# A change to a kernel

A Trainium2 kernel in raw Bass. Each change is traced through the code before it is run; then its result is given, and at the end why.

## The inputs

From the reference program:

~~~python
kernel_name = 'mk_adj_preln_d4_adj_r2_8f47ef'
~~~

The reference program's inputs, by name, type and shape:

~~~text
x: float32 [16, 512, 128]
adj: float32 [512, 512]
L0_gnn_W1: float32 [256, 128]
L0_gnn_b1: float32 [256]
L0_gnn_g1: float32 [256]
L0_gnn_be1: float32 [256]
L0_gnn_W2: float32 [128, 256]
L0_gnn_b2: float32 [128]
L0_gnn_g2: float32 [128]
L0_gnn_be2: float32 [128]
L1_gnn_Wg0: float32 [128, 128]
L1_gnn_bg0: float32 [128]
L1_gnn_Wg1: float32 [128, 128]
L1_gnn_bg1: float32 [128]
L1_gnn_Wih: float32 [4, 512, 128]
L1_gnn_Whh: float32 [4, 512, 128]
L1_gnn_bih: float32 [4, 512]
L1_gnn_bhh: float32 [4, 512]
L2_gnn_alpha_train: float32 [512]
L2_gnn_w: float32 [128, 128]
L2_gnn_d: float32 [128]
L2_gnn_fc_in_w: float32 [128, 128]
L2_gnn_fc_in_b: float32 [128]
L3_gnn_W1: float32 [128, 256]
L3_gnn_W2: float32 [256, 512]
L3_gnn_W3: float32 [512, 128]
~~~

## The kernel

This version passes the check below. Parts that the changes do not touch are left out, as marked.

~~~python
import numpy as np
def graph_stack_kernel(nc, d):
    import concourse.bass as bass
    from concourse import mybir
    from concourse.alu_op_type import AluOpType as ALU
    from contextlib import ExitStack, contextmanager
    from math import comb
    ACT = mybir.ActivationFunctionType
    AX = mybir.AxisListType
    f32, f32r = mybir.dt.float32, mybir.dt.float32r
    B, N, D = d["x"].shape
    P = 128
    NT = N // P
    C1 = d["L0_gnn_W1"].shape[0] // P
# ... lines 15 to 22 left out
    QUADS = B // 4
# ... lines 24 to 34 left out
    def as_f32(ap):
        return ap.bitcast(f32)
    def products(out, w, m, first, last):
        nc.tensor.matmul(out, w[0], m[0], start=first, stop=False)
        nc.tensor.matmul(out, w[0], m[1], start=False, stop=False)
        return nc.tensor.matmul(out, w[1], m[0], start=False, stop=last)
    with ExitStack() as top:
        def sb(ctx, name, shape, dt=f32, side=None):
            return ctx.enter_context(nc.sbuf_tensor(name, shape, dt, side=side))
        def sb2(ctx, name, shape, side=None):
            return sb(ctx, name + "_hi", shape, f32r, side), sb(ctx, name + "_lo", shape, f32r, side)
        in_stage = []
        windows = [sorted(nc.free_semaphores)[38 * n:38 * (n + 1)] for n in range(4)]
        def sem(ctx, name):
            in_stage.append(nc.alloc_semaphore(name=name, num=windows[0][len(in_stage)]))
            return in_stage[-1]
# ... lines 51 to 57 left out
        bank = [top.enter_context(nc.psum_tensor(f"bank{i}", [P, 512], f32)) for i in range(8)]
# ... lines 59 to 75 left out
        def col(name, i=0):
            a, n = rows[name]
            return vec[:, a + i:a + i + 1]
# ... lines 79 to 82 left out
        def wait_apart(eng, semaphore, value):
            eng.wait_ge(semaphore, value)
            for engine, passed in s_passed:
                if engine is eng:
                    eng.sem_inc(passed, 1)
# ... lines 88 to 107 left out
        def ln_std(act, ln, q):
            act.wait_ge(ln.mv_ready, q + 1)
            nc.scalar.activation(std[:], mv[:, :, :, 1], ACT.Sqrt, bias=eps_col[:]).then_inc(ln.std_ready, 1)
# ... lines 111 to 119 left out
        def ln_apply(act, ln, s, q, of=None):
# ... lines 121 to 123 left out
            for t in range(NT):
                last = nc.scalar.activation(XN[s][:, t], X[:, bass.ds(2 * of + s, 1), t].rearrange("p a f -> p (a f)"), ACT.Relu,
                                            bias=shift[:, s, t:t + 1], scale=rstd[:, s, t:t + 1])
            last.then_inc(ln.xn_ready[s], 1)
        def ln_split(eng, ln, s, q, used=None, used_at=None):
            if used is not None:
                eng.wait_ge(used, used_at)
            wait_apart(eng, ln.xn_ready[s], q + 1)
            eng.tensor_copy(HN[s][0][:], XN[s][:]).then_inc(ln.hi_ready[s], 1)
            eng.wait_ge(ln.hi_ready[s], q + 1)
            eng.tensor_tensor(HN[s][1][:], XN[s][:], as_f32(HN[s][0][:]), ALU.subtract).then_inc(ln.ready[s], 1)
# ... lines 135 to 138 left out
        def ln_first_stats(dve, ln):
            for s in range(2):
                dve.sem_inc(ln.ready[s], 1)
# ... lines 142 to 145 left out
        def ln_taken(eng, ln):
            if eng is nc.vector:
                counts = ((ln.stats_ready, 1), (ln.mv_ready, 1), (ln.rstd_ready, 2))
            elif eng is nc.scalar:
# ... lines 150 to 152 left out
            for semaphore, n in counts:
                eng.sem_inc(semaphore, n)
        def ln_split_all(pool, ln, used, per=1):
            ln_taken(pool, ln)
            ln_split(pool, ln, 0, 1, used, per)
            with pool.Fori(0, PAIRS - 2) as q:
# ... lines 159 to 161 left out
        def all_pairs(eng, pair):
            pair(0, True, 3)
            with eng.Fori(0, PAIRS - 4) as j:
# ... lines 165 to 167 left out
        def aggregate(out, h, matT):
            for m in range(NT):
                last = products(out, (h[0][:, m], h[1][:, m]), (matT[0][:, m], matT[1][:, m]), m == 0, m == NT - 1)
            return last
        lstm = top.enter_context(ExitStack())
        w_n = sb(lstm, "w_n", [P, D])
        fc_n = sb(lstm, "fc_n", [P, D])
        WihT = sb2(lstm, "WihT", [P, SKIPS, GATES * D])
        WhhT = sb2(lstm, "WhhT", [P, SKIPS - 1, GATES * D])
        l1 = lstm.enter_context(ExitStack())
# ... lines 178 to 188 stand in the diff
        bn = sb(l0, "bn", [P, C1 + 1, 2])
        bn_std = sb(l0, "bn_std", [P, C1 + 1])
        bn_rstd = sb(l0, "bn_rstd", [P, C1 + 1])
        bn_scale = sb(l0, "bn_scale", [P, C1 + 1])
        bn_shift = sb(l0, "bn_shift", [P, C1 + 1])
        l0a = l0.enter_context(ExitStack())
        AhT = sb2(l0a, "AhT", [P, NT, N])
        with stage() as c:
            A = H1[:, 0, 0:NT]
            wih = H1[:, 0, 4:4 + SKIPS].rearrange("p l (g k) -> p l g k", g=GATES)
            whh = H1[:, 0, 8:8 + SKIPS].rearrange("p l (g k) -> p l g k", g=GATES)
            vrows = sb(c, "vrows", [NVEC, P])
            bg0_row = sb(c, "bg0_row", [1, D])
            w1n = sb(c, "w1n", [P, C1, D])
            w2n = sb(c, "w2n", [P, C1 * P])
            wgn = sb(c, "wgn", [P, 2, D])
# ... lines 205 to 223 left out
            s_hi = sem(c, "weight_hi_ready")
            s_lo = sem(c, "weight_lo_ready")
            s_wg = sem(c, "gcn_weights_hi_ready")
# ... lines 227 to 234 left out
            s_AhT = sem(c, "scaled_adj_transposed")
            s_Ahhi = sem(c, "AhT_hi_ready")
            s_bc = sem(c, "broadcasts_ready")
# ... lines 238 to 244 stand in the diff
            block = c.enter_context(nc.Block())
            @block.sync
            def _(sp):
                def load_x(q):
                    return sp.dma_start(X[:, 4 * q:4 * q + 4], d["x"][4 * q:4 * q + 4].rearrange("b (t p) f -> p b t f", p=P))
                sp.dma_start(A, d["adj"].rearrange("(t p) n -> p t n", p=P)).then_inc(s_A, 16)
                load_x(0).then_inc(s_x0, 16)
                srcs = {"bih": d["L1_gnn_bih"], "bhh": d["L1_gnn_bhh"]}
                for name in ("bih", "bhh"):
                    a, n = rows[name]
                    sp.dma_start(vrows[a:a + n, :], srcs[name].rearrange("l (g p) -> (l g) p", p=P)).then_inc(s_vec, 16)
                for name, key in (("b1", "L0_gnn_b1"), ("g1", "L0_gnn_g1"), ("be1", "L0_gnn_be1"), ("b2", "L0_gnn_b2"),
                                  ("g2", "L0_gnn_g2"), ("be2", "L0_gnn_be2"), ("bg1", "L1_gnn_bg1"),
                                  ("d", "L2_gnn_d"), ("fcb", "L2_gnn_fc_in_b")):
                    a, n = rows[name]
                    sp.dma_start(vrows[a:a + n, :], d[key].rearrange("(r p) -> r p", p=P)).then_inc(s_vec, 16)
                sp.dma_start(wih, d["L1_gnn_Wih"].rearrange("l (g p) k -> p l g k", p=P)).then_inc(s_lw, 16)
                sp.dma_start(whh, d["L1_gnn_Whh"].rearrange("l (g p) k -> p l g k", p=P)).then_inc(s_lw, 16)
                for q in range(1, QUADS):
                    load_x(q).then_inc(s_x, 16)
                sp.dma_start(adj[:], d["adj"].rearrange("(t p) n -> p t n", p=P)).then_inc(s_x, 16)
                sp.dma_start(w_n[:], d["L2_gnn_w"]).then_inc(s_x, 16)
                sp.dma_start(fc_n[:], d["L2_gnn_fc_in_w"]).then_inc(s_x, 16)
            @block.scalar
            def _(act):
                act.dma_start(alpha_half[:], d["L2_gnn_alpha_train"].rearrange("(t p) -> p t", p=P), allow_slow_non_contiguous=True).then_inc(s_alpha, 16)
                act.dma_start(w1n[:], d["L0_gnn_W1"].rearrange("(c p) k -> p c k", p=P)).then_inc(s_w, 16)
                act.dma_start(w2n[:], d["L0_gnn_W2"]).then_inc(s_w, 16)
                act.dma_start(wgn[:, 0], d["L1_gnn_Wg0"]).then_inc(s_w, 16)
                act.dma_start(wgn[:, 1], d["L1_gnn_Wg1"]).then_inc(s_w, 16)
                act.dma_start(bg0_row[:], d["L1_gnn_bg0"].rearrange("(a n) -> a n", a=1)).then_inc(s_w, 16)
                act.wait_ge(s_alpha, 16)
                nc.scalar.activation(alpha_half[:], alpha_half[:], ACT.Sigmoid).then_inc(s_sig, 1)
                for u in range(NT):
                    act.wait_ge(s_AT, u + 1)
                    nc.scalar.activation(AT[0][:, u], bank[u][:], ACT.Copy).then_inc(s_AThi, 1)
# ... lines 281 to 287 stand in the diff
                    act.wait_ge(s_dinv, 1)
                    nc.scalar.activation(AhT[0][:, u], bank[u][:], ACT.Copy, scale=dinv[:, u:u + 1]).then_inc(s_Ahhi, 1)
                ln_std(act, ln, 0)
                for j, (tiles, dst) in enumerate(w_jobs):
# ... lines 292 to 298 stand in the diff
                nc.gpsimd.memset(ones[:], 1.0).then_inc(s_const, 1)
                nc.gpsimd.memset(eps_col[:], EPS).then_inc(s_const, 1)
                pool.wait_ge(s_const, 3)
                nc.gpsimd.affine_select(out=ident[:], in_=ident[:], compare_op=ALU.not_equal, fill=1.0, base=0,
                                        pattern=[[-1, P]], channel_multiplier=1).then_inc(s_const, 1)
                pool.wait_ge(s_sig, 1)
                nc.gpsimd.tensor_scalar(alpha_half[:], alpha_half[:], 0.5 * DT, None, ALU.mult).then_inc(s_sig, 1)
# ... lines 306 to 312 stand in the diff
            def _(pe):
                pe.wait_ge(s_const, 4)
                pe.wait_ge(s_A, 16)
# ... lines 316 to 320 left out
                nc.tensor.matmul(bank[4][:, 0:D], ones[0:1, :], bg0_row[:], start=True, stop=True)
# ... lines 322 to 336 left out
                for j, (tiles, dst) in enumerate(w_jobs):
                    if j == 3:
                        pe.wait_ge(s_vecs, 1)
                    if j >= W_BANKS:
                        pe.wait_ge(s_lo, j - W_BANKS + 1)
                    for i, tile in enumerate(tiles):
                        last = nc.tensor.transpose(bank[4 + j % W_BANKS][:, i * P:(i + 1) * P], tile, ident[:])
                    last.then_inc(s_tr, 1)
            @block.vector
            def _(dve):
# ... lines 347 to 349 left out
                nc.vector.tensor_reduce(rowsum[:], A, AX.X, ALU.add).then_inc(s_sum, 1)
# ... lines 351 to 354 left out
                nc.vector.tensor_reduce(diag[:], diag_blocks[:], AX.X, ALU.add).then_inc(s_sum, 1)
                for u in range(NT):
                    dve.wait_ge(s_AThi, u + 1)
                    nc.vector.tensor_reduce(colsum[:, u:u + 1], bank[u][:], AX.X, ALU.add).then_inc(s_sum, 1)
                dve.wait_ge(s_sum, 3 + NT)
                nc.vector.scalar_tensor_tensor(out=deg[:], in0=rowsum[:], scalar=1.0, in1=colsum[:],
                                               op0=ALU.add, op1=ALU.add).then_inc(s_sum, 1)
                dve.wait_ge(s_sum, 4 + NT)
                nc.vector.tensor_tensor(deg[:], deg[:], diag[:], ALU.subtract).then_inc(s_deg, 1)
                for u in range(NT):
                    dve.wait_ge(s_AThi, u + 1)
                    nc.vector.tensor_tensor(AT[1][:, u], bank[u][:], as_f32(AT[0][:, u]), ALU.subtract).then_inc(s_ATlo, 1)
                dve.wait_ge(s_dstd, 1)
                nc.vector.reciprocal(dinv[:], dstd[:]).then_inc(s_dinv, 1)
                for t in range(NT):
                    last = nc.vector.tensor_tensor(A[:, t, t * P:(t + 1) * P], A[:, t, t * P:(t + 1) * P], ident[:], ALU.add)
# ... lines 371 to 381 left out
                nc.vector.tensor_tensor(lstm_bias[:], vec[:, a:a + 4 * SKIPS], vec[:, b:b + 4 * SKIPS], ALU.add).then_inc(s_vecs, 1)
                dve.wait_ge(s_bc, 1)
                for t in range(NT):
                    last = nc.vector.tensor_scalar(bias_g0[:, t], bank[4][:, 0:D], rowsum[:, t:t + 1], None, ALU.mult)
                last.then_inc(s_bc, 1)
                nc.vector.tensor_scalar(bias_g1[:], bank[5][:], col("bg1"), None, ALU.mult).then_inc(s_bc, 1)
                for u in range(NT):
                    dve.wait_ge(s_Ahhi, u + 1)
                    nc.vector.scalar_tensor_tensor(out=AhT[1][:, u], in0=bank[u][:], scalar=dinv[:, u:u + 1],
                                                   in1=as_f32(AhT[0][:, u]), op0=ALU.mult, op1=ALU.subtract)
# ... lines 392 to 397 stand in the diff
                dve.wait_ge(s_x, 16 * (QUADS + 2))
        with stage() as c:
            AG = [sb2(c, f"AG{s}", [P, N]) for s in range(2)]
            ln = LN(c, "l0")
# ... lines 402 to 410 left out
            def _(pe):
                def agg(q, s):
                    pe.wait_ge(ln.ready[s], q + 2)
                    aggregate(bank[s][:], HN[s], AhT).then_inc(s_agg, 1)
                def pair(q, first, left):
                    for s in range(2):
                        b = 2 * q + s
                        pe.wait_ge(s_alo, b + 1)
                        for h in range(C1):
                            pe.wait_ge(s_h1, C1 * b + h + 1)
                            products(bank[2 + 2 * s + h][:], (W1T[0][:, h * P:(h + 1) * P], W1T[1][:, h * P:(h + 1) * P]),
                                     (AG[s][0][:], AG[s][1][:]), True, True).then_inc(s_w1, 1)
                        if left:
                            agg(q + 1, s)
                agg(0, 0)
                agg(0, 1)
                all_pairs(pe, pair)
            @block.scalar
            def _(act):
                def agg_hi(q, s):
                    act.wait_ge(s_agg, 2 * q + s + 1)
                    nc.scalar.activation(AG[s][0][:], bank[s][:], ACT.Copy).then_inc(s_ahi, 1)
                def h1(q, s):
                    b = 2 * q + s
                    for h in range(C1):
                        wait_apart(act, s_w1, C1 * b + h + 1)
                        out = H1[:, h, bass.ds(b, 1)].rearrange("p a n -> p (a n)")
                        nc.scalar.activation(out, bank[2 + 2 * s + h][:], ACT.Identity, bias=col("b1", h)).then_inc(s_h1, 1)
# ... lines 439 to 451 left out
                act.sem_inc(s_h1, FREE)
# ... lines 453 to 461 left out
            def _(pool):
                ln_split_all(pool, ln, s_agg)
            @block.vector
            def _(dve):
                def agg_lo(q, s):
                    dve.wait_ge(s_ahi, 2 * q + s + 1)
                    nc.vector.tensor_tensor(AG[s][1][:], bank[s][:], as_f32(AG[s][0][:]), ALU.subtract).then_inc(s_alo, 1)
                def h1_stats(q, s):
                    b = 2 * q + s
                    for h in range(C1):
                        dve.wait_ge(s_h1, FREE + C1 * b + h + 1)
                        nc.vector.bn_stats(st1[:, h, bass.ds(b, 1)].rearrange("p a k -> p (a k)"),
                                           H1[:, h, bass.ds(b, 1)].rearrange("p a n -> p (a n)"))
# ... lines 475 to 489 left out
                ln_stats(dve, ln, 2)
                agg_lo(0, 1)
                all_pairs(dve, pair)
# ... lines 493 to 510 stand in the diff
            @block.scalar
            def _(act):
                act.wait_ge(s_mv, 1)
                nc.scalar.activation(bn_std[:, 0:C1], bn[:, 0:C1, 1], ACT.Sqrt, bias=eps_col[:]).then_inc(s_std, 1)
                act.wait_ge(s_sc, 4)
# ... lines 516 to 544 stand in the diff
                    last = nc.vector.bn_aggr(bn[:, h], st1[:, h].rearrange("p b k -> p (b k)"))
                last.then_inc(s_mv, 1)
                dve.wait_ge(s_std, 1)
                nc.vector.reciprocal(bn_rstd[:, 0:C1], bn_std[:, 0:C1]).then_inc(s_sc, 1)
                dve.wait_ge(s_sc, 1)
                g, be = rows["g1"][0], rows["be1"][0]
                nc.vector.tensor_tensor(bn_scale[:, 0:C1], bn_rstd[:, 0:C1], vec[:, g:g + C1], ALU.mult).then_inc(s_sc, 1)
                dve.wait_ge(s_sc, 2)
# ... lines 553 to 600 stand in the diff
            s_mv = sem(c, "bn2_mv_ready")
            s_std = sem(c, "bn2_std_ready")
            s_sc = sem(c, "bn2_scale_ready")
            s_y = sem(c, "bn2_applied")
# ... lines 605 to 609 left out
            def _(act):
                act.wait_ge(s_mv, 1)
                nc.scalar.activation(bn_std[:, C1:C1 + 1], bn[:, C1, 1:2], ACT.Sqrt, bias=eps_col[:]).then_inc(s_std, 1)
                act.wait_ge(s_sc, 4)
                def normed(i):
                    for s in range(4):
                        b = 4 * i + s
                        wait_apart(act, s_t, b + 1)
                        nc.scalar.activation(Y2[s][:], H1[:, 0, bass.ds(b, 1)].rearrange("p a n -> p (a n)"), ACT.Identity,
                                             bias=bn_shift[:, C1:C1 + 1], scale=bn_scale[:, C1:C1 + 1]).then_inc(s_y, 1)
                with act.Fori(0, QUADS - 1) as i:
                    normed(i)
                ln_std(act, ln, 0)
                normed(QUADS - 1)
                ln_apply(act, ln, 0, 0)
                ln_apply(act, ln, 1, 0)
            @block.tensor
            def _(pe):
                pe.sem_inc(s_t, 4)
                with pe.Fori(0, QUADS) as i:
                    for s in range(4):
                        b = 4 * i + s
                        pe.wait_ge(s_y, b + 1)
                        pe.wait_ge(s_x, b + 1)
                        for t in range(NT):
                            last = nc.tensor.transpose(bank[s][:, t * P:(t + 1) * P], Y2[s][:, t * P:(t + 1) * P], ident[:])
                        last.then_inc(s_t, 1)
            @block.vector
            def _(dve):
                dve.sem_inc(s_x, 4)
                nc.vector.bn_aggr(bn[:, C1], st2[:].rearrange("p b k -> p (b k)")).then_inc(s_mv, 1)
# ... lines 641 to 643 left out
                nc.vector.tensor_tensor(bn_scale[:, C1:C1 + 1], bn_rstd[:, C1:C1 + 1], col("g2"), ALU.mult).then_inc(s_sc, 1)
# ... lines 645 to 647 left out
                nc.vector.tensor_tensor(bn_shift[:, C1:C1 + 1], col("be2"), bn_shift[:, C1:C1 + 1], ALU.subtract).then_inc(s_sc, 1)
                def add(i):
                    for s in range(4):
                        b = 4 * i + s
                        dve.wait_ge(s_t, 4 + b + 1)
                        xb = X[:, bass.ds(b, 1)].rearrange("p a t f -> p (a t f)")
                        nc.vector.tensor_tensor(xb, bank[s][:], xb, ALU.add).then_inc(s_x, 1)
                add(0)
                dve.wait_ge(s_x, 4 + 2)
                ln_first_stats(dve, ln)
                add(1)
                ln_rstd(dve, ln, 0)
                with dve.Fori(0, QUADS - 2) as i:
                    add(i + 2)
                ln_first_split(dve, ln)
        l0.close()
        l2 = top.enter_context(ExitStack())
        H = sb(l2, "H", [P, B, N], side="right")
        Z1 = sb2(l2, "Z1", [P, 4, NT, D], side="right")
        Pn = adj
        Pns = tuple(part[:].rearrange("p a t f -> p a (t f)") for part in Z1)
        with stage() as c:
# ... lines 670 to 672 left out
            AG = [sb2(c, f"AG1_{s}", [P, N]) for s in range(2)]
            T1 = [sb(c, f"T1_{s}", [P, NT, D]) for s in range(2)]
            G1 = [sb2(c, f"G1_{s}", [P, NT, D]) for s in range(2)]
            AG2 = [sb2(c, f"AG2_{s}", [P, N]) for s in range(2)]
            T2 = [sb(c, f"T2_{s}", [P, N]) for s in range(2)]
            ln = LN(c, "l1")
            s_a1 = sem(c, "l1_first_aggregated")
# ... lines 680 to 685 stand in the diff
            s_a2 = sem(c, "l1_second_aggregated")
            s_a2hi = sem(c, "l1_second_agg_hi_ready")
            s_a2lo = sem(c, "l1_second_agg_lo_ready")
            s_g1 = sem(c, "l1_wg1_done")
            s_t2 = sem(c, "l1_second_sum_ready")
# ... lines 691 to 693 left out
            def _(pe):
                def agg1(q, s):
                    pe.wait_ge(ln.ready[s], q + 2)
                    aggregate(bank[s][:], HN[s], AT).then_inc(s_a1, 1)
                def wg0(q, s):
# ... lines 699 to 713 stand in the diff
                        wg1(q - 1, 1)
                    if left:
                        agg1(q + 1, 0)
# ... lines 717 to 727 left out
            def _(act):
                def agg1_hi(q, s):
                    act.wait_ge(s_a1, 2 * q + s + 1)
                    nc.scalar.activation(AG[s][0][:], bank[s][:], ACT.Copy).then_inc(s_a1hi, 1)
                def h1_hi(q, s):
                    act.wait_ge(s_t1, 2 * q + s + 1)
                    nc.scalar.activation(G1[s][0][:], T1[s][:], ACT.Relu).then_inc(s_h1hi, 1)
                def agg2_hi(q, s):
                    act.wait_ge(s_a2, 2 * q + s + 1)
                    nc.scalar.activation(AG2[s][0][:], bank[4 + s][:], ACT.Copy).then_inc(s_a2hi, 1)
                def H_out(q, s):
                    b = 2 * q + s
                    wait_apart(act, s_t2, 2 + b + 1)
                    nc.scalar.activation(H[:, bass.ds(b, 1)].rearrange("p a n -> p (a n)"), T2[s][:], ACT.Relu).then_inc(s_H, 1)
# ... lines 742 to 760 left out
                act.sem_inc(s_H, 2)
# ... lines 762 to 772 left out
            def _(pool):
                ln_split_all(pool, ln, s_a1)
                for t in range(NT):
                    nc.gpsimd.tensor_scalar(Pn[:, t], adj[:, t], alpha_half[:, t:t + 1], None, ALU.mult).then_inc(s_Pn, 1)
                    nc.gpsimd.tensor_scalar(Pdiag[:, t], ident[:], diag_col[:, t:t + 1], None, ALU.mult).then_inc(s_Pn, 1)
                for t in range(NT):
                    blk = Pn[:, t, t * P:(t + 1) * P]
                    pool.wait_ge(s_Pn, 2 * t + 2)
                    nc.gpsimd.tensor_tensor(blk, blk, Pdiag[:, t], ALU.add).then_inc(s_Pn, 1)
                for t in range(NT):
                    pool.wait_ge(s_Pn, 2 * NT + t + 1)
                    nc.gpsimd.tensor_copy(Pns[0][:, t], Pn[:, t]).then_inc(s_Pnhi, 1)
                for t in range(NT):
                    pool.wait_ge(s_Pnhi, t + 1)
                    nc.gpsimd.tensor_tensor(Pns[1][:, t], Pn[:, t], as_f32(Pns[0][:, t]), ALU.subtract)
            @block.vector
            def _(dve):
                def agg1_lo(q, s):
# ... lines 791 to 799 stand in the diff
                                                   op0=ALU.max, op1=ALU.subtract).then_inc(s_h1lo, 1)
                def agg2_lo(q, s):
                    dve.wait_ge(s_a2hi, 2 * q + s + 1)
                    nc.vector.tensor_tensor(AG2[s][1][:], bank[4 + s][:], as_f32(AG2[s][0][:]), ALU.subtract).then_inc(s_a2lo, 1)
# ... lines 804 to 810 stand in the diff
                        t2(q - 1, 0)
                    t1(q, 0)
                    if not first:
# ... lines 814 to 826 left out
                dve.sem_inc(s_t2, 2)
# ... lines 828 to 836 left out
        class Span:
            def __init__(self, p, before):
                self.p = p
                self.W = N // p
# ... lines 841 to 857 left out
            def columns(self, h, i, t, s):
                p = self.p
                return h[:, bass.ds((2 * i + s) * self.CB, self.CB), t:t + (self.W - 1) * p + 1:p]
# ... lines 861 to 883 left out
        with stage() as c:
# ... lines 885 to 923 left out
            def _(pool):
                def split_x(w, i, t, s):
                    n = w.done(i, t)
                    hi, lo = (w.view(part) for part in slot(w, i, t, s))
# ... lines 928 to 936 left out
                    nc.gpsimd.tensor_copy(hi, x).then_inc(s_xhi[s], 1)
                    pool.wait_ge(s_xhi[s], n + 1)
                    nc.gpsimd.tensor_tensor(lo, x, as_f32(hi), ALU.subtract).then_inc(s_x[s], 1)
# ... lines 940 to 970 left out
            def _(pe):
# ... lines 972 to 986 left out
                def beside_p1(k):
# ... lines 988 to 990 left out
                    elif k == 2:
                        pe.wait_ge(s_PTlo, 3)
                        nc.tensor.transpose(bank[1][:, 0:D], w_n[:], ident[:]).then_inc(s_wt, 1)
# ... lines 994 to 1031 left out
            def _(act):
                def gate_out(w, i, t, s, n, g):
                    act.wait_ge(s_mm[s], w.gates(i, t) + n + 1)
                    out = gate_g[s] if g == G_ else bank[4 * s + g]
                    nc.scalar.activation(out[:, 0:w.CC], bank[4 * s + g][:, 0:w.CC], ACT.Tanh if g == G_ else ACT.Sigmoid,
                                         bias=lstm_bias[:, 4 * (w.p - 1) + g:4 * (w.p - 1) + g + 1]).then_inc(s_gate[s], 1)
# ... lines 1038 to 1049 left out
                for s in range(2):
                    act.sem_inc(s_gate[s], 4)
# ... lines 1052 to 1055 left out
            def _(dve):
                def new_cell(w, i, t, s):
# ... lines 1058 to 1062 left out
                    else:
# ... lines 1064 to 1068 left out
                        nc.vector.tensor_tensor(c_, i_, c_, ALU.add).then_inc(s_cell[s], 1)
# ... lines 1070 to 1074 left out
                def split_h(w, i, t, s):
                    if t < w.p - 1:
# ... lines 1077 to 1079 left out
                        nc.vector.tensor_tensor(hs[s][1][:, 0:w.CC], bank[4 * s + O_][:, 0:w.CC], as_f32(hs[s][0][:, 0:w.CC]),
                                                ALU.subtract).then_inc(s_h[s], 1)
# ... lines 1082 to 1096 left out
                def split_PT(u):
# ... lines 1098 to 1100 left out
                    nc.vector.tensor_tensor(PT[1][:, u], bank[1 + 4 * (u % 2)][:], as_f32(PT[0][:, u]), ALU.subtract).then_inc(s_PTlo, 1)
                def chain_copy(i):
                    dve.wait_ge(s_chain, i + 1)
                    n = 3 if i < STEPS else 2
                    nc.vector.tensor_copy(C[:, STEPS - i, 0:n].rearrange("p c d -> p (c d)"), fill_bank(i)[:, 0:n * D]).then_inc(s_Q, 1)
                def beside_p1(k):
                    if k < 2:
                        split_PT(2 + k)
                    elif k == 3:
                        dve.wait_ge(s_wt, 1)
                        dve.wait_ge(s_wts, 1)
                        nc.vector.tensor_copy(wT[:], bank[1][:, 0:D]).then_inc(s_wts, 1)
                        nc.vector.tensor_scalar(wTd[:], bank[1][:, 0:D], d_col[:], DT, ALU.mult, ALU.mult).then_inc(s_wts, 1)
                    elif 4 <= k <= 4 + STEPS:
                        chain_copy(k - 4)
                    elif k == 5 + STEPS:
                        nc.vector.tensor_reduce(p1[:], Pn[:], AX.X, ALU.add).then_inc(s_p1, 1)
# ... lines 1118 to 1123 left out
                nc.vector.tensor_scalar(d_col[:], col("d"), 0.0, 1.0, ALU.max, ALU.min).then_inc(s_wts, 1)
# ... lines 1125 to 1135 left out
        with stage() as c:
# ... lines 1137 to 1153 left out
            s_y = sem(c, "l2_y_done")
# ... lines 1155 to 1162 left out
            s_t1 = sem(c, "l2_z1_sum_ready")
# ... lines 1164 to 1173 left out
            def _(sp):
                sp.dma_start(adj[:], d["adj"].rearrange("(t p) n -> p t n", p=P)).then_inc(s_adj, 16)
                sp.wait_ge(s_adj, 16)
            @block.tensor
            def _(pe):
# ... lines 1179 to 1200 left out
                def y(q, s):
# ... lines 1202 to 1204 left out
                    last.then_inc(s_y, 1)
                    aggregate(bank[3 * s + 1][:], HN[s], PT).then_inc(s_y, 1)
                    aggregate(bank[3 * s + 2][:], HN[s], P2T).then_inc(s_y, 1)
                def w(q, s, begins=None):
                    b = 2 * q + s
                    pe.wait_ge(s_ylo, KB * b + KB)
                    for t in range(NT):
                        cols = slice(t * P, (t + 1) * P)
# ... lines 1213 to 1226 left out
                def quad(g, more):
# ... lines 1228 to 1236 left out
                    for t in range(NT):
                        if t >= 2:
                            pe.wait_ge(s_t1, NT * g + t - 1)
# ... lines 1240 to 1265 left out
            def _(act):
                def y_hi(q, s):
                    for k in range(KB):
                        act.wait_ge(s_y, KB * (2 * q + s) + k + 1)
                        if k == 0 and (not isinstance(q, int) or q > 0):
                            act.wait_ge(s_w, NT * (2 * q + s - 1))
                        nc.scalar.activation(Y[s][k][0][:], bank[3 * s + k][:], ACT.Copy).then_inc(s_yhi, 1)
                def z_hi(q, s, h):
                    act.wait_ge(s_we, 2 + NT * (2 * q + s) + NT)
                    nc.scalar.activation(Z[0][:, 2 * h + s], WF[:, KI - 1, 2 * h + s], ACT.Copy).then_inc(s_zhi, 1)
                def quad(g, more):
# ... lines 1277 to 1291 left out
                    for t in range(NT):
                        act.wait_ge(s_t1, NT * g + t + 1)
                        nc.scalar.activation(Z1[0][:, :, t], WF[:, 1, :, t], ACT.Copy).then_inc(s_z1hi, 1)
# ... lines 1295 to 1297 left out
                nc.scalar.activation(Ms[0][:], M_and_R[:, :, :, 0], ACT.Copy).then_inc(s_mhi, 1)
                ln_std(act, ln, 0)
                for n in range(2 * NT):
                    act.wait_ge(s_pow, n + 1)
                    m, u = power(n)
                    nc.scalar.activation(m[0][:, u], bank[POW_BANKS[n % len(POW_BANKS)]][:], ACT.Copy).then_inc(s_powhi, 1)
# ... lines 1304 to 1315 left out
            def _(pool):
                def residual(g, j):
                    pool.wait_ge(s_we, 2 + NT * (4 * g + j) + NT)
                    nc.gpsimd.tensor_tensor(WF[:, 0, j].rearrange("p t f -> p (t f)"), WF[:, 0, j].rearrange("p t f -> p (t f)"),
                                            X[:, bass.ds(4 * g + j, 1)].rearrange("p a t f -> p (a t f)"), ALU.add).then_inc(s_wx, 1)
                def quad(g, more):
                    for h in range(2):
                        q = 2 * g + h
                        ln_split(pool, ln, 1, q + 1, s_y, KB * (2 * q + 2))
                        if h == 0 or more:
                            ln_split(pool, ln, 0, q + 2, s_y, KB * (2 * q + 3))
                        residual(g, 2 * h)
                        residual(g, 2 * h + 1)
                ln_split(pool, ln, 0, 0)
                ln_split(pool, ln, 1, 0)
                ln_split(pool, ln, 0, 1, s_y, KB)
                with pool.Fori(0, QUADS - 1) as g:
                    quad(g, True)
                quad(QUADS - 1, False)
            @block.vector
            def _(dve):
                def y_lo(q, s):
                    for k in range(KB):
                        dve.wait_ge(s_yhi, KB * (2 * q + s) + k + 1)
                        nc.vector.tensor_tensor(Y[s][k][1][:], bank[3 * s + k][:], as_f32(Y[s][k][0][:]), ALU.subtract).then_inc(s_ylo, 1)
                def w_out(q, s, h):
                    j = 2 * h + s
                    for t in range(NT):
                        dve.wait_ge(s_w, NT * (2 * q + s) + t + 1)
                        nc.vector.tensor_tensor(WF[:, :, j, t], bank[6 + t % 2][:, 0:KI * D].rearrange("p (i f) -> p i f", i=KI),
                                                bias_w[:, t], ALU.add).then_inc(s_we, 1)
                def z_lo(g, j):
                    dve.wait_ge(s_zhi, 4 * g + j + 1)
                    nc.vector.tensor_tensor(Z[1][:, j], WF[:, KI - 1, j], as_f32(Z[0][:, j]), ALU.subtract).then_inc(s_z, 1)
                def quad(g, more):
# ... lines 1351 to 1367 left out
                    for t in range(NT):
                        dve.wait_ge(s_r1, NT * g + t + 1)
                        nc.vector.tensor_tensor(WF[:, 1, :, t], bank[6 + t % 2][:].rearrange("p (b f) -> p b f", b=4), WF[:, 1, :, t],
                                                ALU.add).then_inc(s_t1, 1)
                        dve.wait_ge(s_z1hi, NT * g + t + 1)
                        nc.vector.tensor_tensor(Z1[1][:, :, t], WF[:, 1, :, t], as_f32(Z1[0][:, :, t]), ALU.subtract).then_inc(s_z1, 1)
# ... lines 1374 to 1376 left out
                    for t in range(NT):
                        dve.wait_ge(s_r2, NT * g + t + 1)
                        nc.vector.tensor_tensor(X[:, bass.ds(4 * g, 4), t], bank[6 + t % 2][:].rearrange("p (b f) -> p b f", b=4),
                                                WF[:, 0, :, t], ALU.add).then_inc(s_xo, 1)
                def add_x(b):
                    dve.wait_ge(s_ht, b + 1)
                    xb = X[:, b].rearrange("p t f -> p (t f)")
                    nc.vector.tensor_tensor(xb, bank[H_BANKS[b % len(H_BANKS)]][:], xb, ALU.add).then_inc(s_hx, 1)
# ... lines 1385 to 1439 left out
        with stage() as c:
# ... lines 1441 to 1448 left out
            s_hi = sem(c, "l3_matrix_hi_ready")
            block = c.enter_context(nc.Block())
            @block.sync
            def _(sp):
                sp.dma_start(w1f[:], d["L3_gnn_W1"]).then_inc(s_w, 16)
                sp.dma_start(w2f[:], d["L3_gnn_W2"].rearrange("(t p) n -> p t n", p=P)).then_inc(s_w, 16)
                sp.dma_start(w3f[:], d["L3_gnn_W3"].rearrange("(t p) n -> p t n", p=P)).then_inc(s_w, 16)
            @block.tensor
            def _(pe):
                pe.wait_ge(s_sq, NT)
                for u in range(NT):
                    for t in range(NT):
                        last = nc.tensor.transpose(bank[u][:, t * P:(t + 1) * P], A3[:, t, u * P:(u + 1) * P], ident[:])
                    last.then_inc(s_T, 1)
            @block.gpsimd
            def _(pool):
                for t in range(NT - 1, NT):
                    nc.gpsimd.tensor_tensor(A3[:, t], adj[:, t], adj[:, t], ALU.mult).then_inc(s_sq, 1)
            @block.scalar
            def _(act):
                for u in range(NT):
                    act.wait_ge(s_T, u + 1)
                    nc.scalar.activation(WqT[0][:, u], bank[u][:], ACT.Copy).then_inc(s_hi, 1)
                act.wait_ge(s_w, 48)
                nc.scalar.activation(W1s[0][:], w1f[:], ACT.Copy).then_inc(s_whi, 1)
                nc.scalar.activation(W2s[0][:], w2f[:], ACT.Copy).then_inc(s_whi, 1)
                nc.scalar.activation(W3s[0][:], w3f[:], ACT.Copy).then_inc(s_whi, 1)
            @block.vector
            def _(dve):
                for t in range(NT - 1):
                    nc.vector.tensor_tensor(A3[:, t], adj[:, t], adj[:, t], ALU.mult).then_inc(s_sq, 1)
                for u in range(NT):
                    dve.wait_ge(s_hi, u + 1)
                    nc.vector.tensor_tensor(WqT[1][:, u], bank[u][:], as_f32(WqT[0][:, u]), ALU.subtract)
                dve.wait_ge(s_whi, 3)
                nc.vector.tensor_tensor(W1s[1][:], w1f[:], as_f32(W1s[0][:]), ALU.subtract)
                nc.vector.tensor_tensor(W2s[1][:], w2f[:], as_f32(W2s[0][:]), ALU.subtract)
                nc.vector.tensor_tensor(W3s[1][:], w3f[:], as_f32(W3s[0][:]), ALU.subtract)
        with stage() as c:
# ... lines 1488 to 1522 left out
            def _(pe):
# ... lines 1524 to 1602 left out
            def _(act):
# ... lines 1604 to 1666 left out
            def _(pool):
                ln_split_all(pool, ln, s_u1)
            @block.vector
            def _(dve):
# ... lines 1671 to 1733 left out
            def _(sp):
                with sp.Fori(0, QUADS) as g:
                    for t in range(NT):
                        sp.wait_ge(s_fo, 1 + NT * g + t + 1)
                        sp.dma_start(d["out"][bass.ds(4 * g, 4), t * P:(t + 1) * P, :].rearrange("b p f -> p b f"),
                                     X[:, bass.ds(4 * g, 4), t]).then_inc(s_out, 16)
                sp.wait_ge(s_out, 16 * NT * QUADS)
# ... lines 1741 to 1754 left out
~~~

## The check

Each version is built for the chip and then run in the instruction-level simulator with its race detector on. The run must end, and the outputs must be finite and agree with the reference within bounds. A version can fail by a data race, a semaphore race, a deadlock, NaN or inf, wrong values, a read of memory that it has not written, or a refusal by the build. The simulator fills memory that was never written with NaN and refuses most reads of bytes that still belong to an earlier tile.

## Change 1, to the kernel above

~~~diff
--- before.py
+++ after.py
@@ -178,11 +178,11 @@
         AT = sb2(l1, "AT", [P, NT, N])
         bias_g0 = sb(l1, "bias_g0", [P, NT, D])
         bias_g1 = sb(l1, "bias_g1", [P, N])
-        Wg0 = sb2(l1, "Wg0", [P, D])
+        Wg0 = sb(l1, "Wg0_hi_lo", [P, 2, D], f32r)
         Wg1 = sb2(l1, "Wg1", [P, D])
         l0 = l1.enter_context(ExitStack())
         W1T = sb2(l0, "W1T", [P, C1 * P])
-        W2T = sb2(l0, "W2T", [P, C1, D])
+        W2T = sb(l0, "W2T", [P, C1, D])
         H1 = sb(l0, "H1", [P, C1, B, N])
         st1 = sb(l0, "st1", [P, C1, B, 6])
         st2 = sb(l0, "st2", [P, B, 6])
@@ -238,7 +238,7 @@
             s_alpha = sem(c, "alpha_loaded")
             s_sig = sem(c, "alpha_sigmoid_ready")
             w_jobs = [([w1n[:, 0], w1n[:, 1]], (W1T[0][:], W1T[1][:])),
-                      ([w2n[:, 0:P], w2n[:, P:2 * P]], (W2T[0][:].rearrange("p c d -> p (c d)"), W2T[1][:].rearrange("p c d -> p (c d)")))]
+                      ([w2n[:, 0:P], w2n[:, P:2 * P]], (W2T[:, 0], None))]
             w_jobs += [([wih[:, l, g] for g in range(GATES)], (WihT[0][:, l], WihT[1][:, l])) for l in range(SKIPS)]
             w_jobs += [([whh[:, l, g] for g in range(GATES)], (WhhT[0][:, l - 1], WhhT[1][:, l - 1])) for l in range(1, SKIPS)]
             W_BANKS = 4
@@ -281,7 +281,7 @@
                 act.wait_ge(s_deg, 1)
                 nc.scalar.activation(dstd[:], deg[:], ACT.Sqrt).then_inc(s_dstd, 1)
                 act.wait_ge(s_w, 80)
-                nc.scalar.activation(Wg0[0][:], wgn[:, 0], ACT.Copy).then_inc(s_wg, 1)
+                nc.scalar.activation(Wg0[:, 0], wgn[:, 0], ACT.Copy).then_inc(s_wg, 1)
                 nc.scalar.activation(Wg1[0][:], wgn[:, 1], ACT.Copy).then_inc(s_wg, 1)
                 for u in range(NT):
                     act.wait_ge(s_AhT, u + 1)
@@ -292,7 +292,8 @@
                     if j in (2, 5):
                         ln_apply(act, ln, j // 3, 0)
                     act.wait_ge(s_tr, j + 1)
-                    nc.scalar.activation(dst[0], bank[4 + j % W_BANKS][:, 0:P * len(tiles)], ACT.Copy).then_inc(s_hi, 1)
+                    n = len(tiles) if dst[1] is not None else 1
+                    nc.scalar.activation(dst[0], bank[4 + j % W_BANKS][:, 0:P * n], ACT.Copy).then_inc(s_hi, 1)
             @block.gpsimd
             def _(pool):
                 nc.gpsimd.memset(ident[:], 0.0).then_inc(s_const, 1)
@@ -306,7 +307,7 @@
                 pool.wait_ge(s_sig, 2)
                 nc.gpsimd.tensor_scalar(diag_col[:], alpha_half[:], -1.0, 1.0 - DT, ALU.mult, ALU.add)
                 pool.wait_ge(s_wg, 2)
-                nc.gpsimd.tensor_tensor(Wg0[1][:], wgn[:, 0], as_f32(Wg0[0][:]), ALU.subtract)
+                nc.gpsimd.tensor_tensor(Wg0[:, 1], wgn[:, 0], as_f32(Wg0[:, 0]), ALU.subtract)
                 nc.gpsimd.tensor_tensor(Wg1[1][:], wgn[:, 1], as_f32(Wg1[0][:]), ALU.subtract)
                 ln_split(nc.gpsimd, ln, 0, 0)
             @block.tensor
@@ -392,6 +393,9 @@
                 ln_rstd(dve, ln, 0)
                 for j, (tiles, dst) in enumerate(w_jobs):
                     dve.wait_ge(s_hi, j + 1)
+                    if dst[1] is None:
+                        nc.vector.tensor_copy(W2T[:, 1], bank[4 + j % W_BANKS][:, P:2 * P]).then_inc(s_lo, 1)
+                        continue
                     nc.vector.tensor_tensor(dst[1], bank[4 + j % W_BANKS][:, 0:P * len(tiles)], as_f32(dst[0]),
                                             ALU.subtract).then_inc(s_lo, 1)
                 ln_split(nc.vector, ln, 1, 0)
@@ -493,18 +497,10 @@
         l0a.close()
         with stage() as c:
             Y1 = [sb(c, f"Y1_{s}", [P, C1, N]) for s in range(4)]
-            Y1s = [sb2(c, f"Y1s_{s}", [P, C1, N]) for s in range(2)]
-            DVE_COLS = C1 * N // 2
-            def low_part(eng, s, cols):
-                y, hi, lo = (v.rearrange("p c n -> p (c n)") for v in (Y1[s][:], as_f32(Y1s[s % 2][0][:]), Y1s[s % 2][1][:]))
-                return eng.tensor_tensor(lo[:, cols], y[:, cols], hi[:, cols], ALU.subtract)
             s_mv = sem(c, "bn1_mv_ready")
             s_std = sem(c, "bn1_std_ready")
             s_sc = sem(c, "bn1_scale_ready")
             s_y = sem(c, "bn1_applied")
-            s_hi = sem(c, "bn1_hi_ready")
-            s_lo = sem(c, "bn1_lo_ready")
-            s_lo1 = sem(c, "bn1_lo_second_ready")
             s_w2 = sem(c, "w2_done")
             s_o = sem(c, "out2_ready")
             block = c.enter_context(nc.Block())
@@ -516,29 +512,15 @@
                 def bn1(g, s, ahead=True):
                     b = 4 * g + s
                     if ahead:
-                        act.wait_ge(s_lo, b - 3)
-                        wait_apart(act, s_lo1, b - 3)
+                        wait_apart(act, s_w2, b - 3)
                     for h in range(C1):
                         nc.scalar.activation(Y1[s][:, h], H1[:, h, bass.ds(b, 1)].rearrange("p a n -> p (a n)"), ACT.Relu,
                                              bias=bn_shift[:, h:h + 1], scale=bn_scale[:, h:h + 1]).then_inc(s_y, 1)
-                def out2(g, s):
-                    b = 4 * g + s
-                    wait_apart(act, s_w2, b + 1)
-                    nc.scalar.activation(H1[:, 0, bass.ds(b, 1)].rearrange("p a n -> p (a n)"), bank[s][:], ACT.Identity,
-                                         bias=col("b2")).then_inc(s_o, 1)
-                act.sem_inc(s_o, 4)
-                bn1(0, 0, ahead=False)
-                bn1(0, 1, ahead=False)
-                bn1(0, 2, ahead=False)
-                out2(0, 0)
-                bn1(0, 3, ahead=False)
-                out2(0, 1)
+                for s in range(4):
+                    bn1(0, s, ahead=False)
                 with act.Fori(0, QUADS - 1) as g:
                     for s in range(4):
                         bn1(g + 1, s)
-                        out2(g + s // 2, (s + 2) % 4)
-                out2(QUADS - 1, 2)
-                out2(QUADS - 1, 3)
             @block.vector
             def _(dve):
                 for h in range(C1):
@@ -553,48 +535,26 @@
                 nc.vector.tensor_tensor(bn_shift[:, 0:C1], bn[:, 0:C1, 0], bn_scale[:, 0:C1], ALU.mult).then_inc(s_sc, 1)
                 dve.wait_ge(s_sc, 3)
                 nc.vector.tensor_tensor(bn_shift[:, 0:C1], vec[:, be:be + C1], bn_shift[:, 0:C1], ALU.subtract).then_inc(s_sc, 1)
-                def split(g, s, ahead=True):
+                def out2(g, s):
                     b = 4 * g + s
-                    dve.wait_ge(s_y, C1 * b + C1)
-                    if ahead:
-                        dve.wait_ge(s_w2, b - 1)
-                    nc.vector.tensor_copy(Y1s[s % 2][0][:], Y1[s][:]).then_inc(s_hi, 1)
-                    dve.wait_ge(s_hi, b + 1)
-                    low_part(nc.vector, s, slice(0, DVE_COLS)).then_inc(s_lo, 1)
-                def out2_stats(g, s):
-                    b = 4 * g + s
+                    out = H1[:, 0, bass.ds(b, 1)].rearrange("p a n -> p (a n)")
+                    dve.wait_ge(s_w2, b + 1)
+                    nc.vector.tensor_scalar(out, bank[s][:], col("b2"), None, ALU.add).then_inc(s_o, 1)
                     dve.wait_ge(s_o, 4 + b + 1)
-                    nc.vector.bn_stats(st2[:, bass.ds(b, 1)].rearrange("p a k -> p (a k)"),
-                                       H1[:, 0, bass.ds(b, 1)].rearrange("p a n -> p (a n)"))
-                split(0, 0, ahead=False)
-                split(0, 1, ahead=False)
-                split(0, 2)
-                out2_stats(0, 0)
-                split(0, 3)
-                out2_stats(0, 1)
-                with dve.Fori(0, QUADS - 1) as g:
+                    nc.vector.bn_stats(st2[:, bass.ds(b, 1)].rearrange("p a k -> p (a k)"), out)
+                dve.sem_inc(s_o, 4)
+                with dve.Fori(0, QUADS) as g:
                     for s in range(4):
-                        split(g + 1, s)
-                        out2_stats(g + s // 2, (s + 2) % 4)
-                out2_stats(QUADS - 1, 2)
-                out2_stats(QUADS - 1, 3)
-            @block.gpsimd
-            def _(pool):
-                with pool.Fori(0, QUADS) as g:
-                    for s in range(4):
-                        pool.wait_ge(s_hi, 4 * g + s + 1)
-                        low_part(nc.gpsimd, s, slice(DVE_COLS, C1 * N)).then_inc(s_lo1, 1)
+                        out2(g, s)
             @block.tensor
             def _(pe):
                 with pe.Fori(0, QUADS) as g:
                     for s in range(4):
                         b = 4 * g + s
-                        pe.wait_ge(s_lo, b + 1)
-                        pe.wait_ge(s_lo1, b + 1)
                         pe.wait_ge(s_o, b + 1)
                         for h in range(C1):
-                            last = products(bank[s][:], (W2T[0][:, h], W2T[1][:, h]), (Y1s[s % 2][0][:, h], Y1s[s % 2][1][:, h]),
-                                            h == 0, h == C1 - 1)
+                            pe.wait_ge(s_y, C1 * b + h + 1)
+                            last = nc.tensor.matmul(bank[s][:], W2T[:, h], Y1[s][:, h], start=(h == 0), stop=(h == C1 - 1))
                         last.then_inc(s_w2, 1)
         with stage() as c:
             Y2 = [sb(c, f"Y2_{s}", [P, N]) for s in range(4)]
@@ -680,6 +640,9 @@
             s_a1hi = sem(c, "l1_first_agg_hi_ready")
             s_a1lo = sem(c, "l1_first_agg_lo_ready")
             s_g0 = sem(c, "l1_wg0_done")
+            T0 = sb(c, "T0", [P, NT, D])
+            G0_BANK = ((2, 3), (6, 7))
+            s_t0 = sem(c, "l1_first_part_ready")
             s_t1 = sem(c, "l1_first_sum_ready")
             s_h1hi = sem(c, "l1_h1_hi_ready")
             s_h1lo = sem(c, "l1_h1_lo_ready")
@@ -699,15 +662,18 @@
                     pe.wait_ge(s_a1lo, 2 * q + s + 1)
                     for t in range(NT):
                         cols = slice(t * P, (t + 1) * P)
-                        last = products(bank[2 + s][:, cols], (AG[s][0][:, cols], AG[s][1][:, cols]), (Wg0[0][:], Wg0[1][:]), True, True)
-                    last.then_inc(s_g0, 1)
+                        out = bank[G0_BANK[s][t // 2]][:, (t % 2) * 2 * D:(t % 2 + 1) * 2 * D]
+                        nc.tensor.matmul(out, AG[s][0][:, cols], Wg0[:].rearrange("p a d -> p (a d)"), start=True, stop=False)
+                        last = nc.tensor.matmul(out[:, 0:D], AG[s][1][:, cols], Wg0[:, 0], start=False, stop=True)
+                        if t % 2 == 1:
+                            last.then_inc(s_g0, 1)
                 def agg2(q, s):
                     pe.wait_ge(s_h1lo, 2 * q + s + 1)
+                    pe.wait_ge(s_t2, 2 * q + s + 1)
                     aggregate(bank[4 + s][:], G1[s], AT).then_inc(s_a2, 1)
                 def wg1(q, s):
                     pe.wait_ge(s_a2lo, 2 * q + s + 1)
-                    pe.wait_ge(s_t2, 2 * q + s + 1)
-                    products(bank[6 + s][:], (Wg1[0][:], Wg1[1][:]), (AG2[s][0][:], AG2[s][1][:]), True, True).then_inc(s_g1, 1)
+                    products(bank[4 + s][:], (Wg1[0][:], Wg1[1][:]), (AG2[s][0][:], AG2[s][1][:]), True, True).then_inc(s_g1, 1)
                 def pair(q, first, left):
                     wg0(q, 0)
                     if not first:
@@ -791,9 +757,17 @@
                     dve.wait_ge(s_a1hi, 2 * q + s + 1)
                     nc.vector.tensor_tensor(AG[s][1][:], bank[s][:], as_f32(AG[s][0][:]), ALU.subtract).then_inc(s_a1lo, 1)
                 def t1(q, s):
-                    dve.wait_ge(s_g0, 2 * q + s + 1)
-                    nc.vector.tensor_tensor(T1[s][:].rearrange("p t f -> p (t f)"), bank[2 + s][:],
-                                            bias_g0[:].rearrange("p t f -> p (t f)"), ALU.add).then_inc(s_t1, 1)
+                    for half in range(2):
+                        ts = slice(2 * half, 2 * half + 2)
+                        parts = bank[G0_BANK[s][half]][:].rearrange("p (t a f) -> p t a f", t=2, a=2)
+                        dve.wait_ge(s_g0, 2 * (2 * q + s) + half + 1)
+                        nc.vector.tensor_tensor(T0[:, ts], parts[:, :, 0], bias_g0[:, ts], ALU.add).then_inc(s_t0, 1)
+                    for half in range(2):
+                        ts = slice(2 * half, 2 * half + 2)
+                        parts = bank[G0_BANK[s][half]][:].rearrange("p (t a f) -> p t a f", t=2, a=2)
+                        dve.wait_ge(s_t0, 2 * (2 * q + s) + half + 1)
+                        last = nc.vector.tensor_tensor(T1[s][:, ts], parts[:, :, 1], T0[:, ts], ALU.add)
+                    last.then_inc(s_t1, 1)
                 def h1_lo(q, s):
                     dve.wait_ge(s_h1hi, 2 * q + s + 1)
                     nc.vector.scalar_tensor_tensor(out=G1[s][1][:], in0=T1[s][:], scalar=0.0, in1=as_f32(G1[s][0][:]),
@@ -804,7 +778,7 @@
                 def t2(q, s):
                     dve.wait_ge(s_g1, 2 * q + s + 1)
                     dve.wait_ge(s_H, 2 * q + s + 1)
-                    nc.vector.tensor_tensor(T2[s][:], bank[6 + s][:], bias_g1[:], ALU.add).then_inc(s_t2, 1)
+                    nc.vector.tensor_tensor(T2[s][:], bank[4 + s][:], bias_g1[:], ALU.add).then_inc(s_t2, 1)
                 def pair(q, first, left):
                     if not first:
                         agg2_lo(q - 1, 1)
~~~

### Trace

1. The diff, in order.
 - `Wg0` becomes one f32r tensor [P,2,D]; `W2T` becomes one f32 tensor [P,C1,D].
 - Job 1 of `w_jobs` gets `(W2T[:, 0], None)`; ACT copies one tile and DVE the other.
 - The `Wg0` writers on ACT and Pool use the new slices.
 - Stage bn1 drops `Y1s`, `s_hi`, `s_lo`, `s_lo1` and the Pool block. Output bias moves to DVE, and PE does plain f32 matmuls.
 - Stage l1 adds `T0` and `s_t0`; `wg0` uses banks 2,3 and 6,7; `wg1` moves to bank 4+s; `agg2` takes the `s_t2` wait; `t1` has four ops; `t2` reads bank 4+s.

2. Weight job j=1. PE transposes two tiles into bank 5, columns 0:128 and 128:256, then increments `s_tr` to 2. ACT computes n=1 and writes [P,128] into `W2T[:, 0]`, giving `s_hi`=2. DVE waits `s_hi` ≥ 2 and copies columns 128:256 into `W2T[:, 1]`, then raises `s_lo` to 2. Does job 5 overwrite bank 5 early? PE waits `s_lo` ≥ 5-4+1 = 2, which comes after both reads. Both engines never read bank 5 at once, because DVE waits for ACT's completion. Every byte of `W2T` is written for C1=2 (the two tiles `0:P`, `P:2*P`). The `continue` still increments `s_lo`, so later counts hold.

3. `Wg0`. ACT writes `Wg0[:, 0]` with `s_wg`. Pool waits `s_wg` ≥ 2, reads `as_f32(Wg0[:, 0])` and writes `Wg0[:, 1]`, SBUF only, which is legal for Pool. High and low land side by side, as the [P,256] view later expects.

4. bn1, buffer `Y1[s]`. Trips b=0..3 are written without a wait. At b=4, ACT waits `s_w2` ≥ 1, meaning image 0's second matmul finished reading `Y1[0]`. At b=7 it needs 4, image 3. The last trip b=B-1 needs B-4, image B-5. Each matches b-4 exactly. PE reads half h after `s_y` ≥ 2b+h+1; ACT issues the h writes in that order, so b=0 gives 1 and 2.

5. bn1, bank[s]. DVE adds 4 to `s_o` by `dve.sem_inc(s_o, 4)`. PE for b=0..3 needs at most 4. For b=4 it needs 5, which is image 0's `tensor_scalar`, the reader of bank 0. For b=9 it needs 10, image 5. DVE waits `s_w2` ≥ b+1 before reading. The bias-adding op increments to 4+b+1, and DVE waits for that before `bn_stats` reads `out`, so the same-engine read after write has the semaphore that the Trainium skill's VectorE page requires.

6. Can DVE overwrite `H1[:, 0, b]` while ACT still reads it for `Y1`? DVE waits `s_w2` for b; that matmul followed `s_y` ≥ 2b+2; that follows both ACT reads. Ordered. The removed Pool waits guarded accesses of the Pool block, which is removed too. The new matmul has both operands f32, K=128, M=128, N=512, one full bank. `start=(h == 0)` overwrites and h=1 adds, giving W2 applied to both halves. The effect of one fewer `wait_apart` call depends on `s_passed`, whose lines are left out; nothing printed ties it to a total.

7. l1 `wg0`, written bits. For t=0, s=0, the first matmul with start=True clears bank 2 and writes columns 0:256 as hi·hi and hi·lo. The second adds lo·hi onto 0:128, whose bits are set. For t=1, start=True clears the whole bank's bits again, then fills 256:512. Does this lose t=0? Its accumulation is already finished, and the Trainium skill's PSUM page says only bits, not data, are cleared. Then columns 256:384 get their addition on fresh bits. t=2,3 repeat in bank 3. Columns 128:256 never see stop=True; that page says the last flag has no observable effect on hardware.

8. `s_g0` counts. PE increments at t=1 and t=3. For q=0,s=0 the values are 1,2; for s=1 they are 3,4; for q=3,s=1 they are 15,16. DVE's 2*(2q+s)+half+1 gives the same. The first half's increment releases bank 2 while PE writes bank 3, a different bank.

9. `t1` arithmetic. `parts[:, :, 0]` is [P,2,128], plus `bias_g0`, into `T0`; then `parts[:, :, 1]` plus `T0` into `T1`. The view (t a f) with 256 columns per t agrees with the writer. Each op has one PSUM input and one SBUF input. `s_t0` for q=0,s=0 is 1,2, waited as 1,2; for s=1 it is 3,4. The last `T1` write carries `s_t1`, once per image, so ACT's count stays 2q+s+1. Reusing `T0` at the next image is a DVE write after a DVE read on a strict FIFO engine, with completed-op waits between.

10. Reuse of banks 6,7: `wg0(q,1)` must follow `t1(q-1,1)`. In PE's pair, `wg1(q - 1, 1)` is already issued near the front; it waited `s_a2lo`, hence `s_a2`, hence `agg2(q-1,1)`, hence `s_h1lo`, which follows `T1` being finished. For banks 2,3 the same chain goes through `agg2(q-1,0)`; its place is in left-out lines. `wg0(q,0)` also waits `s_a1lo`, whose DVE order is unseen too. The old bank 2 had the same reader at the same program point, and the second loop's reads precede the `s_t1` increment, so the release chain covers both banks.

11. Bank 4+s now holds two products. `wg1(q,s)` overwrites it after `s_a2lo` ≥ 2q+s+1; `agg2_lo` waited for `agg2_hi`, so both readers are done. `t2` reads after `s_g1`. Next, `agg2(q,s)` waits `s_t2` ≥ 2q+s+1. With the initial 2, `t2(q-1,s)` yields 2+2(q-1)+s+1 = 2q+s+1. At q=0 the needs are 1 and 2, met by `dve.sem_inc(s_t2, 2)`. At q=5,s=1 the need is 12, met by `t2(4,1)`.

12. Does moving that wait earlier close a cycle? `agg2(q,0)` needs `t2(q-1,0)`, which DVE issues before `t1(q, 0)`, already needed through `s_h1lo`. `agg2(q,1)` needs `t2(q-1,1)`, which needs `wg1(q - 1, 1)`, issued by PE at the pair's front. DVE's place for `t2(q-1,1)` is left out. It follows the second `if not first`, and no printed line makes it depend on `agg2(q,1)`.

13. Other overwrites. `AG[s]` is rewritten only after `s_a1` of the next aggregation, and PE issues `agg1(q + 1, 0)` after `wg0(q, 0)`. `AG2[s]` is protected likewise by `s_a2`. `T0` adds 2 KiB in a stage whose total cannot be formed; the semaphore window is 38 and one name is added.

14. No fault emerges. The riskiest new access is the reuse of bank 4+s by `agg2`, closed by `pe.wait_ge(s_t2, 2 * q + s + 1)`. The residual risk lies in the unprinted order of the l1 pairs. The forecast is a pass.

Verdict before the run: it passes the check (chance of passing: 83 in 100).

### Result

The version passed the check. It also gave the right result on a Trainium2 chip.

## Why change 1 passed

A near version failed with a semaphore race:

~~~text
SemaphoreRace: PE (I-230) waits for semaphore $122 weight_lo_ready >= 1, which can be met by DVE (I-342) (incremented it to 1) and also by DVE (I-344) (incremented it to 2): on hardware the wait may pass after either.
~~~

From that version to this one:

~~~diff
--- before.py
+++ after.py
@@ -239,5 +239,5 @@
             s_sig = sem(c, "alpha_sigmoid_ready")
             w_jobs = [([w1n[:, 0], w1n[:, 1]], (W1T[0][:], W1T[1][:])),
-                      ([w2n[:, 0:P], w2n[:, P:2 * P]], (W2T[:].rearrange("p c d -> p (c d)"), None))]
+                      ([w2n[:, 0:P], w2n[:, P:2 * P]], (W2T[:, 0], None))]
             w_jobs += [([wih[:, l, g] for g in range(GATES)], (WihT[0][:, l], WihT[1][:, l])) for l in range(SKIPS)]
             w_jobs += [([whh[:, l, g] for g in range(GATES)], (WhhT[0][:, l - 1], WhhT[1][:, l - 1])) for l in range(1, SKIPS)]
@@ -293,5 +293,6 @@
                         ln_apply(act, ln, j // 3, 0)
                     act.wait_ge(s_tr, j + 1)
-                    nc.scalar.activation(dst[0], bank[4 + j % W_BANKS][:, 0:P * len(tiles)], ACT.Copy).then_inc(s_hi, 1)
+                    n = len(tiles) if dst[1] is not None else 1
+                    nc.scalar.activation(dst[0], bank[4 + j % W_BANKS][:, 0:P * n], ACT.Copy).then_inc(s_hi, 1)
             @block.gpsimd
             def _(pool):
@@ -394,5 +395,5 @@
                     dve.wait_ge(s_hi, j + 1)
                     if dst[1] is None:
-                        dve.sem_inc(s_lo, 1)
+                        nc.vector.tensor_copy(W2T[:, 1], bank[4 + j % W_BANKS][:, P:2 * P]).then_inc(s_lo, 1)
                         continue
                     nc.vector.tensor_tensor(dst[1], bank[4 + j % W_BANKS][:, 0:P * len(tiles)], as_f32(dst[0]),
~~~

The easiest place to break was job 1 of `w_jobs`, which has no low part. PE reuses bank 5 at j=5 and waits `s_lo` at j-W_BANKS+1, so every job must raise `s_lo` once, ordered after the earlier increments or after the waits that count only those.

In the near version DVE did `dve.sem_inc(s_lo, 1)` for job 1. The message says PE's wait for `weight_lo_ready >= 1` could be met by DVE (I-342), to 1, or by DVE (I-344), to 2. By the order of the loop these are job 0's subtraction and that bare increment. DVE's only wait between them was `s_hi` for job 1, which says nothing about job 0's subtraction having finished reading bank 4. The Trainium skill's PSUM page gives the rule: the sequencer waits only for earlier instructions to be dispatched, so its increment is no completion signal.

In this version the increment rides on `nc.vector.tensor_copy(W2T[:, 1], ...)`, an engine instruction behind job 0's subtraction in DVE's strict FIFO. It also marks the end of a real read of bank 5. ACT's copy is cut to `P * n` columns and `W2T[:, 0]`, so the two engines fill separate halves of `W2T`.

The trace in hindsight. Step 2 covered the deciding place: it put `s_lo`=2 on the `tensor_copy` after both reads of bank 5. It did not ask why the increment sits on an engine instruction, the point the near run shows.

Step 13 is right that `AG2[s]` is protected by `s_a2`, but brief. `wg1(q - 1, s)` reads `AG2[s]` and PE issues it before `agg2(q, s)`; matmuls complete in program order, so the `s_a2` that ACT awaits before the overwrite also shows that read finished. The new `agg2` wait on `s_t2`, which follows `s_g1`, orders the same read a second time.

Steps 10 and 12 rested on left-out pair lines, and step 6 on `s_passed`. The pass settles those orders for the simulator, and step 13's uncomputed space total for the build.

To carry over. When a job in a counted series loses its engine instruction, check that its semaphore increment is still ordered after the earlier ones, as on an engine instruction behind them, or after the waits that count only those, since a sequencer increment alone does not show that they completed.
